# A change to a kernel

A Trainium2 kernel in Tile for eight cores. Each change is traced through the code before it is run; then its result is given, and at the end why.

## The inputs

From the reference program:

~~~python
kernel_name = 'mk_recurrent_d2_jaxref_r8_aeaab0'
~~~

The reference program's inputs, by name, type and shape, before any split over the cores:

~~~text
L0_attn_hidden_states: bfloat16 [2, 512, 256]
L0_attn_Wq: bfloat16 [256, 256]
L0_attn_Wk: bfloat16 [256, 64]
L0_attn_Wv: bfloat16 [256, 64]
L0_attn_Wo: bfloat16 [256, 256]
L0_ffn_w_gate_up: bfloat16 [2048, 256]
L0_ffn_w_down: bfloat16 [256, 1024]
L1_attn_W_in: bfloat16 [768, 256]
L1_attn_b_in: bfloat16 [768]
L1_attn_W_out: bfloat16 [256, 256]
L1_attn_b_out: bfloat16 [256]
L1_ffn_router_w: bfloat16 [256, 8]
L1_ffn_gate_w: bfloat16 [8, 256, 512]
L1_ffn_up_w: bfloat16 [8, 256, 512]
L1_ffn_down_w: bfloat16 [8, 512, 256]
~~~

## The kernel

This version passes the check below.

~~~python
import numpy as np
import ml_dtypes
from concourse import mybir
import concourse.bass as bass
from concourse.libnrt import ArmIdentity
from concourse.kernels.custom_comms.operand import get_peer_info
BF = mybir.dt.bfloat16
F32 = mybir.dt.float32
F16 = mybir.dt.float16
U32 = mybir.dt.uint32
ALU = mybir.AluOpType
AX = mybir.AxisListType
ACTF = mybir.ActivationFunctionType
ENG = mybir.EngineType
THETA = 10000.0
def input_shard_spec():
    return {"L0_attn_hidden_states": ("core_a", None, None)}
def _rank0_routes():
    arms = [ArmIdentity(k, n=512) for k in range(512)]
    at = {(a.node_id_4, a.logical): a for a in arms}
    chip = lambda a: (a.node_id_4, a.logical - a.logical % 8)
    peers = [get_peer_info(a.pa, at[chip(a)].pa) for a in arms]
    total = {}
    for a, p in zip(arms, peers):
        total.setdefault(chip(a), [0, 0])[a.logical % 8 // 4] += 3 * p.peer_dma_mask.bit_count()
    return [(p, total[chip(a)]) for a, p in zip(arms, peers)]
def _tables():
    f0 = 1.0 / THETA ** (np.arange(0, 8, 2, dtype=np.float32) / 8.0)
    pos = np.arange(512, dtype=np.float32)
    ang = pos[:, None] * np.repeat(f0, 2)[None, :]
    sg8 = np.where(np.arange(8) % 2 == 0, -1.0, 1.0)[None, :]
    cs0 = np.concatenate([np.cos(ang), np.ones((512, 8)), np.sin(ang) * sg8], axis=1).astype(np.float32)
    f1 = 1.0 / THETA ** (np.arange(0, 128, 2, dtype=np.float32) / 128.0)
    a1 = pos[:, None] * np.repeat(f1, 2)[None, :]
    c1, s1 = np.cos(a1), np.sin(a1) * np.where(np.arange(128) % 2 == 0, -1.0, 1.0)[None, :]
    own = np.zeros((8, 128, 4 * 128 + 8), np.float32)
    for r in range(8):
        t = slice((r % 4) * 128, (r % 4) * 128 + 128)
        own[r, :, 0:128] = c1[t].T
        own[r, :, 128:256] = s1[t].T
        own[r, :, 256:384] = c1[t]
        own[r, :, 384:512] = s1[t]
        own[r, :, 512 + (r // 4) * 4: 516 + (r // 4) * 4] = 1.0
    cst = np.zeros((128, 128 + 8), np.float32)
    cst[:, 0:128] = np.eye(128)
    cst[:, 128:136] = np.arange(8)[None, :]
    bf = ml_dtypes.bfloat16
    return cs0, own.reshape(8 * 128, 520).astype(bf), cst.astype(bf)
def kernel(tc, ins, outs):
    nc = tc.nc
    V, A, G, T, S = nc.vector, nc.scalar, nc.gpsimd, nc.tensor, nc.sync
    cs0_np, own_np, cst_np = _tables()
    cs0_d = nc.inline_tensor(cs0_np, name="cs0_tab")
    own_d = nc.inline_tensor(own_np, name="own_tab")
    cst_d = nc.inline_tensor(cst_np, name="cst_tab")
    x = ins["L0_attn_hidden_states"][:, :, :].rearrange("b s d -> (b s) d")
    out = outs[0]
    with tc.sbuf_pool(name="c", bufs=1) as cp, tc.sbuf_pool(name="w", bufs=2) as wp, \
            tc.psum_pool(name="ps", bufs=1) as pp, \
            tc.manual_schedule(engines={ENG.PE, ENG.Activation, ENG.DVE, ENG.Pool, ENG.SP}):
        bank = {"S": 4, "T": 3, "mo": 1}
        def ps(tag, shape, dt=F32):
            return pp.tile(shape, dt, name=tag, tag=tag, bufs=bank[tag])
        pidp = T.partition_id()
        dum = cp.tile([128, 8], F32, name="dum")
        V.memset(dum[:], 0.0)
        A.activation(dum[:, 0:4], dum[:, 4:8], ACTF.Exp)
        xb = cp.tile([128, 4, 256], BF, name="xb")
        S.dma_start(out=xb[:], in_=x.rearrange("(a p) d -> p a d", p=128))
        xT = cp.tile([128, 2, 512], BF, name="xT")
        S.dma_start_transpose(out=xT[:], in_=x)
        wkv = cp.tile([128, 2, 160], BF, name="wkv")
        wq = cp.tile([128, 2, 384], BF, name="wq")
        A.dma_start(out=wkv[:, :, 0:64], in_=ins["L0_attn_Wk"].rearrange("(k p) c -> p k c", p=128))
        A.dma_start(out=wkv[:, :, 96:160], in_=ins["L0_attn_Wv"].rearrange("(k p) c -> p k c", p=128))
        A.dma_start(out=wq[:, :, 0:256], in_=ins["L0_attn_Wq"].rearrange("(k p) c -> p k c", p=128))
        cst = cp.tile([128, 136], BF, name="cst")
        S.dma_start(out=cst[:], in_=cst_d[:, :])
        rpk = cp.tile([128, 4, 24], F32, name="rpk")
        S.dma_start(out=rpk[:], in_=cs0_d[:, :].rearrange("(a p) c -> p a c", p=128))
        wguT = cp.tile([128, 2, 2048], BF, name="wguT")
        wgu = ins["L0_ffn_w_gate_up"]
        for c in range(2):
            for g in (0, 1024):
                S.dma_start_transpose(out=wguT[:, :, g + c * 512:g + c * 512 + 512], in_=wgu[g + c * 512:g + c * 512 + 512, :])
        wdT = cp.tile([128, 8, 256], BF, name="wdT")
        S.dma_start_transpose(out=wdT[:], in_=ins["L0_ffn_w_down"][:, :])
        winT = cp.tile([128, 2, 768], BF, name="winT")
        S.dma_start_transpose(out=winT[:], in_=ins["L1_attn_W_in"][:, :])
        woT = cp.tile([128, 2, 256], BF, name="woT")
        S.dma_start_transpose(out=woT[:], in_=ins["L1_attn_W_out"][:, :])
        wo = cp.tile([128, 2, 256], BF, name="wo")
        S.dma_start(out=wo[:], in_=ins["L0_attn_Wo"].rearrange("(k p) c -> p k c", p=128))
        bpad = cp.tile([128, 1024 + 128], BF, name="bpad")
        S.dma_start(out=bpad[:, 0:768], in_=ins["L1_attn_b_in"].rearrange("(o n) -> o n", o=1).broadcast_to([128, 768]))
        S.dma_start(out=bpad[:, 768:1024], in_=ins["L1_attn_b_out"].rearrange("(o n) -> o n", o=1).broadcast_to([128, 256]))
        rw = cp.tile([128, 2, 8], BF, name="rw")
        S.dma_start(out=rw[:], in_=ins["L1_ffn_router_w"].rearrange("(k p) e -> p k e", p=128))
        pids = S.partition_id()
        own = cp.tile([128, 520], BF, name="own")
        S.dma_start(out=own[:], in_=own_d[bass.ds(pids * 128, 128), :])
        gw = [cp.tile([128, 2, 512], BF, name=f"gw{e}") for e in range(8)]
        uw = [cp.tile([128, 2, 512], BF, name=f"uw{e}") for e in range(8)]
        dw = [cp.tile([128, 4, 256], BF, name=f"dw{e}") for e in range(8)]
        for e in range(8):
            S.dma_start(out=gw[e][:], in_=ins["L1_ffn_gate_w"][e].rearrange("(k p) i -> p k i", p=128))
            S.dma_start(out=uw[e][:], in_=ins["L1_ffn_up_w"][e].rearrange("(k p) i -> p k i", p=128))
            S.dma_start(out=dw[e][:], in_=ins["L1_ffn_down_w"][e].rearrange("(k p) i -> p k i", p=128))
        idb = cst[:, 0:128]
        mhalf = cp.tile([128, 4], F32, name="mhalf")
        V.memset(mhalf[:], -0.5)
        meanw = cp.tile([128, 128], BF, name="meanw")
        V.memset(meanw[:], 1.0 / 256)
        zz = cp.tile([128, 512], BF, name="zz")
        V.memset(zz[:], 1.0)
        onesb = cp.tile([128, 128], BF, name="onesb")
        V.memset(onesb[:], 1.0 / 128)
        kx = cp.tile([128, 16, 64], BF, name="kx")
        V.memset(kx[:], 0.0)
        V.memset(kx[:, :, 48:49], 1.0)
        negm = cp.tile([128, 8, 128], BF, name="negm")
        V.memset(negm[:], 0.0)
        qx = cp.tile([128, 2, 4, 2, 64], BF, name="qx")
        G.memset(qx[:], 0.0)
        ve = cp.tile([128, 4, 4, 33], BF, name="ve")
        G.memset(ve[:], 1.0)
        every = [cp.tile([128, 4, 256], BF, name=f"every{h}") for h in range(2)]
        pidv = V.partition_id()
        own_v = pidv % 4
        def warm(n, tag):
            wt = ps(tag, [128, 512])
            for _ in range(n):
                T.matmul(wt[:], lhsT=meanw[:], rhs=zz[:], start=True, stop=True)
        warm(6, "S")
        for w, lo, n in ((wkv, 64, 4), (wq, 256, 16)):
            for o in range(2):
                G.tensor_copy(w[:, :, lo + o:lo + n * 8:2].rearrange("p k (h d) -> p k h d", d=4),
                              w[:, :, 0:n * 16].rearrange("p k (h d) -> p k h d", d=16)[:, :, :, 1 - o:8:2])
        ssq = cp.tile([128, 4], F32, name="ssq")
        for i in range(4):
            sqd = wp.tile([128, 256], BF, name=f"sqd{i % 2}")
            if i % 2:
                A.activation(sqd[:], xb[:, i, :], ACTF.Square, scale=1.0 / 16, accum_out=ssq[:, i:i + 1])
            else:
                V.scalar_tensor_tensor(out=sqd[:], in0=xb[:, i, :], scalar=1.0 / 256, in1=xb[:, i, :], op0=ALU.mult, op1=ALU.mult, accum_out=ssq[:, i:i + 1])
        xo = cp.tile([128, 256], BF, name="xo")
        V.tensor_copy(xo[:].unsqueeze(1), xb[:, bass.ds(own_v, 1), :])
        mps = ps("mo", [128, 4])
        for i in range(4):
            for k in range(2):
                T.matmul(mps[:, i:i + 1], lhsT=xT[:, k, i * 128:(i + 1) * 128], rhs=meanw[:, 0:1], start=k == 0, stop=k == 1)
        csk = ps("S", [128, 160])
        for k in range(2):
            T.matmul(csk[:], lhsT=meanw[:], rhs=wkv[:, k, :], start=k == 0, stop=k == 1)
        kvp = [ps("T", [128, 2, 160]) for _ in range(2)]
        for i in range(4):
            for k in range(2):
                T.matmul(kvp[i // 2][:, i % 2, :], lhsT=xT[:, k, i * 128:(i + 1) * 128], rhs=wkv[:, k, :], start=k == 0, stop=k == 1)
        csq, qps = ps("S", [128, 384]), ps("S", [128, 384])
        for o, z in ((csq, lambda k: meanw[:]), (qps, lambda k: xT[:, k, bass.ds((pidp % 4) * 128, 128)])):
            for vp in range(2):
                for at, lo, n in ((vp * 192, vp * 128, 128), (vp * 192 + 128, 256 + vp * 64, 64)):
                    for k in range(2):
                        T.matmul(o[:, at:at + n], lhsT=z(k), rhs=wq[:, k, lo:lo + n], start=k == 0, stop=k == 1)
        warm(8, "S")
        cs = cp.tile([128, 160], F32, name="cs")
        A.activation(cs[:], csk[:], ACTF.Copy, scale=256.0)
        vr = cp.tile([128, 4, 64], F32, name="vr")
        for i in range(2):
            A.copy(vr[:, i * 2:i * 2 + 2, :], kvp[i][:, :, 96:160])
        cq = cp.tile([128, 384], F32, name="cq")
        A.activation(cq[:], csq[:], ACTF.Copy, scale=256.0)
        sc = cp.tile([128, 4, 2], F32, name="sc")
        rs, nmr = sc[:, :, 0], sc[:, :, 1]
        nm = cp.tile([128, 4], F32, name="nm")
        V.tensor_scalar(out=nm[:], in0=mps[:], scalar1=-1.0, scalar2=None, op0=ALU.mult)
        m2 = cp.tile([128, 4], F32, name="m2")
        V.scalar_tensor_tensor(out=m2[:], in0=nm[:], scalar=-1.0, in1=nm[:], op0=ALU.mult, op1=ALU.mult)
        var = cp.tile([128, 4], F32, name="var")
        V.scalar_tensor_tensor(out=var[:], in0=ssq[:], scalar=1e-5, in1=m2[:], op0=ALU.add, op1=ALU.add)
        G.tensor_tensor(out=rs, in0=var[:], in1=mhalf[:], op=ALU.pow)
        nmo = cp.tile([128, 1], F32, name="nmo")
        V.tensor_copy(nmo[:], nm[:, bass.ds(own_v, 1)])
        kvu = cp.tile([128, 4, 96], F32, name="kvu")
        def fold(i):
            V.scalar_tensor_tensor(out=kvu[:, i, :], in0=cs[:, 0:96], scalar=nm[:, i:i + 1], in1=kvp[i // 2][:, i % 2, 0:96], op0=ALU.mult, op1=ALU.add)
        for i in range(4):
            fold(i)
        rk = cp.tile([128, 4, 24], F32, name="rk")
        V.tensor_tensor(out=rk[:], in0=rpk[:], in1=rs.unsqueeze(2).broadcast_to([128, 4, 24]), op=ALU.mult)
        V.tensor_tensor(out=nmr, in0=nm[:], in1=rs, op=ALU.mult)
        rq = cp.tile([128, 24], F32, name="rq")
        V.tensor_scalar(out=rq[:].unsqueeze(1), in0=rk[:, bass.ds(own_v, 1), :], scalar1=0.25, scalar2=None, op0=ALU.mult)
        own2 = cp.tile([128, 2], F32, name="own2")
        V.tensor_copy(own2[:].unsqueeze(1), sc[:, bass.ds(own_v, 1), :])
        xn = cp.tile([128, 256], F32, name="xn")
        xh = cp.tile([128, 2, 256], BF, name="xh")
        G.tensor_scalar(out=xn[:], in0=xo[:], scalar1=own2[:, 0:1], scalar2=own2[:, 1:2], op0=ALU.mult, op1=ALU.add)
        A.activation(xh[:, 0, :], xo[:], ACTF.Identity, scale=own2[:, 0:1], bias=own2[:, 1:2])
        G.tensor_tensor(out=xh[:, 1, :], in0=xn[:], in1=xh[:, 0, :], op=ALU.subtract)
        xhT = cp.tile([128, 4, 128], BF, name="xhT")
        xhp = ps("mo", [128, 4, 128], BF)
        def xhTr(u):
            for k in range(2):
                T.transpose(xhp[:, u * 2 + k, :], xh[:, u, k * 128:(k + 1) * 128], idb)
            A.copy(xhT[:, u * 2:u * 2 + 2, :], xhp[:, u * 2:u * 2 + 2, :])
        kn = cp.tile([128, 4, 4, 16], F32, name="kn")
        ks = cp.tile([128, 4, 4, 8], F32, name="ks")
        qn = cp.tile([128, 16, 16], F32, name="qn")
        qs = cp.tile([128, 16, 8], F32, name="qs")
        qu = cp.tile([128, 384], F32, name="qu")
        knf = kn[:].rearrange("p t v d -> p (t v) d")
        qxf = qx[:].rearrange("p a j u c -> p (a j) (u c)")
        qv = [qn[:, vp * 8:vp * 8 + 8, :].rearrange("p (u j) d -> p j u d", u=2) for vp in range(2)]
        half = [slice(0, 8), slice(8, 16)]
        def q_fold(vp):
            o = vp * 192
            V.scalar_tensor_tensor(out=qu[:, o:o + 192], in0=cq[:, o:o + 192], scalar=nmo[:], in1=qps[:, o:o + 192], op0=ALU.mult, op1=ALU.add)
        def q_rot(vp, E):
            o, hs = vp * 192, half[vp]
            E.tensor_tensor(out=qn[:, hs, :], in0=qu[:, o:o + 128].rearrange("p (h d) -> p h d", d=16), in1=rq[:, 0:16].unsqueeze(1).broadcast_to([128, 8, 16]), op=ALU.mult)
            E.tensor_tensor(out=qs[:, hs, :], in0=qu[:, o + 128:o + 192].rearrange("p (h d) -> p h d", d=8), in1=rq[:, 16:24].unsqueeze(1).broadcast_to([128, 8, 8]), op=ALU.mult)
        def q_add(vp, E):
            hs = half[vp]
            E.tensor_tensor(out=qn[:, hs, 0:8], in0=qn[:, hs, 0:8], in1=qs[:, hs, :], op=ALU.add)
        def q_lo(vp, E):
            E.tensor_tensor(out=qx[:, vp, :, :, 16:32], in0=qv[vp], in1=qx[:, vp, :, :, 0:16], op=ALU.subtract)
        V.tensor_tensor(out=kn[:], in0=kvu[:, :, 0:64].rearrange("p t (v d) -> p t v d", d=16), in1=rk[:, :, 0:16].unsqueeze(2).broadcast_to([128, 4, 4, 16]), op=ALU.mult)
        V.tensor_tensor(out=ks[:], in0=kvu[:, :, 64:96].rearrange("p t (v d) -> p t v d", d=8), in1=rk[:, :, 16:24].unsqueeze(2).broadcast_to([128, 4, 4, 8]), op=ALU.mult)
        q_fold(0)
        V.tensor_tensor(out=kn[:, :, :, 0:8], in0=kn[:, :, :, 0:8], in1=ks[:], op=ALU.add)
        xhTr(0)
        A.copy(kx[:, :, 0:16], knf)
        xhTr(1)
        G.tensor_copy(kx[:, :, 16:32], kx[:, :, 0:16])
        q_rot(0, V)
        q_add(0, V)
        V.tensor_tensor(out=kx[:, :, 32:48], in0=knf, in1=kx[:, :, 0:16], op=ALU.subtract)
        V.tensor_copy(qx[:, 0, :, :, 0:16], qv[0])
        A.copy(qx[:, 0, :, :, 32:48], qv[0])
        q_lo(0, V)
        q_fold(1)
        q_rot(1, V)
        vn = cp.tile([128, 4, 64], F32, name="vn")
        G.tensor_tensor(out=vn[:], in0=cs[:, 96:160].unsqueeze(1).broadcast_to([128, 4, 64]), in1=nm[:].unsqueeze(2).broadcast_to([128, 4, 64]), op=ALU.mult)
        G.tensor_tensor(out=vn[:], in0=vn[:], in1=vr[:], op=ALU.add)
        G.tensor_tensor(out=vn[:], in0=vn[:], in1=rs.unsqueeze(2).broadcast_to([128, 4, 64]), op=ALU.mult)
        vv = vn[:].rearrange("p t (v d) -> p t v d", v=4)
        G.tensor_copy(ve[:, :, :, 0:16], vv)
        G.tensor_tensor(out=ve[:, :, :, 16:32], in0=vv, in1=ve[:, :, :, 0:16], op=ALU.subtract)
        h0 = cp.tile([128, 2, 8, 128], BF, name="h0")
        fg, fth = {}, {}
        def ffn(c, part=None, quarter=None):
            if (part != 1 and quarter is None) or quarter == 0:
                fg[c] = ps("S" if c > 1 else "T", [128, 4, 128])
            for s in range(4):
                if (part is not None and s // 2 != part) or (quarter is not None and s != quarter):
                    continue
                o = (s // 2) * 1024 + (c * 2 + s % 2) * 128
                for u in range(4):
                    T.matmul(fg[c][:, s, :], lhsT=wguT[:, u % 2, o:o + 128], rhs=xhT[:, u, :], start=u == 0, stop=u == 3)
        def ffn_half(c, u):
            if u == 0:
                fg[c] = ps("T", [128, 4, 128])
            for s in range(4):
                o = (s // 2) * 1024 + (c * 2 + s % 2) * 128
                for k in range(2):
                    T.matmul(fg[c][:, s, :], lhsT=wguT[:, k, o:o + 128], rhs=xhT[:, u * 2 + k, :], start=u + k + s == 0, stop=u + k + s == 5)
        def ffn_act(c):
            th = wp.tile([128, 2, 128], F32, name="th", bufs=4)
            A.activation(th[:], fg[c][:, 0:2, :], ACTF.Tanh, scale=0.5)
            gs = None
            if c < 3:
                gs = wp.tile([128, 2, 128], F32, name="gs", bufs=4)
                A.copy(gs[:], fg[c][:, 0:2, :])
            fth[c] = th, gs
        def ffn_mul(c):
            th, gs = fth[c]
            V.scalar_tensor_tensor(out=th[:], in0=th[:], scalar=1.0, in1=fg[c][:, 2:4, :], op0=ALU.add, op1=ALU.mult)
            hf = wp.tile([128, 2, 128], F32, name="hf")
            cc = slice(c * 2, c * 2 + 2)
            E = G if c < 3 else V
            E.tensor_tensor(out=hf[:], in0=gs[:] if c < 3 else fg[c][:, 0:2, :], in1=th[:], op=ALU.mult)
            G.tensor_copy(h0[:, 0, cc, :], hf[:])
            G.tensor_tensor(out=h0[:, 1, cc, :], in0=hf[:], in1=h0[:, 0, cc, :], op=ALU.subtract)
        kT = cp.tile([128, 2, 512], BF, name="kT")
        kxf = kx[:].rearrange("p (t v) c -> p t (v c)", v=4)
        qT = cp.tile([128, 8, 128], BF, name="qT")
        q2 = cp.tile([128, 8, 128], BF, name="q2")
        atT = cp.tile([128, 2, 2, 128], BF, name="atT")
        rc = cp.tile([128, 16], F32, name="rc")
        af = cp.tile([128, 16, 16], F32, name="af")
        ao = cp.tile([128, 16, 16], F32, name="ao")
        ah = cp.tile([128, 2, 2, 128], BF, name="ah")
        sS, opsT, pT = {}, {}, {}
        mo = [None]
        def strip(u):
            return slice(64 * u, 64 * u + 64)
        def kTr(vp, cp_):
            ktp = ps("S", [128, 512], BF)
            for t in range(4):
                T.transpose(ktp[:, t * 128:(t + 1) * 128], kxf[:, t, vp * 128:(vp + 1) * 128], idb)
            cp_(kT[:, vp, :], ktp[:])
        qtp = {}
        def qTr(vp, cp_):
            qtp[vp] = ps("S", [128, 4, 128], BF)
            for j in range(4):
                T.transpose(qtp[vp][:, j, :], qxf[:, vp * 4 + j, :], idb)
            if cp_ is not None:
                qTc(vp, cp_)
        def qTc(vp, cp_):
            cp_(qT[:, vp * 4:vp * 4 + 4, :], qtp[vp][:])
        def Smm(w):
            if w > 7:
                return
            for u in range(2):
                sS[w, u] = ps("S", [128, 512])
                T.matmul(sS[w, u][:], lhsT=qT[strip(u), w, :], rhs=kT[strip(u), w // 4, :], start=True, stop=True, tile_position=(64 * u, 0))
        def mx(w, u):
            if w > 7:
                return
            V.tensor_reduce(out=negm[:, w, 64 * u + 48:64 * u + 49], in_=sS[w, u][:], axis=AX.X, op=ALU.max, negate=True)
        def aug(w):
            if w > 7:
                return
            if mo[0] is None:
                mo[0] = ps("mo", [128, 512])
            mp = mo[0][:, 384:512] if w < 6 else ps("S", [128, 128])[:]
            T.matmul(mp, lhsT=idb, rhs=qT[:, w, :], start=True, stop=False)
            T.matmul(mp, lhsT=negm[:, w, :], rhs=idb, start=False, stop=True)
            A.copy(q2[:, w, :], mp)
        sT = {}
        def st(w):
            if w > 7:
                return
            sT[w] = [ps("T", [128, 4, 128]) for _ in range(2)]
            for t in range(4):
                for u in range(2):
                    T.matmul(sT[w][u][:, t, :], lhsT=kT[strip(u), w // 4, t * 128:(t + 1) * 128], rhs=q2[strip(u), w, :], start=True, stop=True, tile_position=(64 * u, 0))
        def ex(w, u):
            pT[w, u] = wp.tile([128, 4, 128], F16, name="pT", tag="pT", bufs=6)
            A.activation(pT[w, u][:], sT[w][u][:], ACTF.Exp)
        def pv(w):
            if w < 0:
                return
            vp, j = w // 4, w % 4
            if j == 0:
                opsT[vp] = mo[0][:, 0:264].rearrange("p (h c) -> p h c", c=33)
            if w == 7:
                opsT[2] = ps("S", [128, 2, 33])
            for u in range(2):
                o = opsT[2][:, u, :] if w == 7 else opsT[vp][:, j * 2 + u, :]
                for t in range(4):
                    T.matmul(o, lhsT=pT[w, u][:, t, :], rhs=ve[:, t, vp * 2 + u, :], start=t == 0, stop=t == 3)
        def norm(g):
            vp, j0, j1 = ((0, 0, 4), (1, 0, 3), (1, 3, 4))[g]
            n = (j1 - j0) * 2
            o = opsT[g][:, 0:n, :]
            hs = slice(vp * 8 + j0 * 2, vp * 8 + j1 * 2)
            V.reciprocal(rc[:, hs], o[:, :, 32])
            yield
            V.tensor_reduce(out=ao[:, hs, :], in_=o[:, :, 0:32].rearrange("p h (s d) -> p h d s", s=2), axis=AX.X, op=ALU.add)
            yield
            E = V
            jud = lambda t: t.rearrange("p (u j d) -> p j u d", j=4, d=16)[:, j0:j1]
            avf = jud(af[:, vp * 8:vp * 8 + 8, :].rearrange("p h d -> p (h d)"))
            E.tensor_tensor(out=avf, in0=ao[:, hs, :].rearrange("p (j u) d -> p j u d", u=2), in1=rc[:, hs].rearrange("p (j u) -> p j u", u=2).unsqueeze(3).broadcast_to([128, j1 - j0, 2, 16]), op=ALU.mult)
            yield
            E.tensor_copy(jud(ah[:, vp, 0, :]), avf)
            yield
            E.tensor_tensor(out=jud(ah[:, vp, 1, :]), in0=avf, in1=jud(ah[:, vp, 0, :]), op=ALU.subtract)
            yield
        def normT(vp):
            tp = ps("S", [128, 2, 128], BF)
            for u in range(2):
                T.transpose(tp[:, u, :], ah[:, vp, u, :], idb)
            V.tensor_copy(atT[:, vp], tp[:])
        f0 = [None]
        def down(c):
            if c == 0:
                f0[0] = ps("S", [128, 256])
            for b in (c * 2, c * 2 + 1):
                for u in range(2):
                    T.matmul(f0[0][:], lhsT=h0[:, u, b, :], rhs=wdT[:, b, :], start=u + b == 0, stop=u == 1 and b == 7)
        ffn_half(0, 0)
        kTr(0, A.copy)
        ffn_half(1, 0)
        qTr(0, V.tensor_copy)
        q_add(1, V)
        ffn_half(0, 1)
        ffn_act(0)
        A.copy(qx[:, 1, :, :, 0:16], qv[1])
        q_lo(1, G)
        A.copy(qx[:, 1, :, :, 32:48], qv[1])
        Smm(0)
        Smm(1)
        ffn_half(1, 1)
        ffn_act(1)
        mx(0, 0)
        ffn_mul(0)
        mx(0, 1)
        aug(0)
        kTr(1, A.copy)
        mx(1, 0)
        ffn_mul(1)
        mx(1, 1)
        ffn(2, quarter=0)
        st(0)
        Smm(2)
        ex(0, 0)
        qTr(1, None)
        aug(1)
        qTc(1, A.copy)
        ffn(2, quarter=1)
        quarters = {0: ((2, 2),), 1: ((2, 3),), 2: ((3, 0),), 3: ((3, 1),), 4: ((3, 2),), 5: ((3, 3),)}
        for w in range(8):
            mx(w + 2, 0)
            mx(w + 2, 1)
            if w == 2:
                ffn_mul(2)
            if w:
                ex(w, 0)
                pv(w - 1)
                aug(w + 1)
            for c, q in quarters.get(w, ()):
                ffn(c, quarter=q)
            Smm(w + 3)
            st(w + 1)
            ex(w, 1)
            if w == 1:
                ffn_act(2)
            if w == 4:
                n0 = norm(0)
                next(n0)
                next(n0)
            if w == 5:
                for _ in n0:
                    pass
            if w == 6:
                ffn_act(3)
                ffn_mul(3)
                down(0)
                normT(0)
        down(1)
        pv(7)
        n1, n2 = norm(1), norm(2)
        for n in (n1, n1, n1, n2, n1, n2, n1, n2, n2, n2):
            next(n)
        down(2)
        down(3)
        A.activation(dum[:, 0:4], dum[:, 4:8], ACTF.Silu)
        s0 = ps("S", [128, 256])
        for u in range(2):
            T.matmul(s0[:], lhsT=atT[:, 0, u, :], rhs=wo[:, 0, :], start=u == 0, stop=False)
        g0 = cp.tile([128, 256], F32, name="g0")
        A.activation(g0[:], f0[0][:], ACTF.Silu, scale=0.5)
        normT(1)
        for u in range(2):
            T.matmul(s0[:], lhsT=atT[:, 1, u, :], rhs=wo[:, 1, :], start=False, stop=u == 1)
        warm(10, "S")
        x1 = cp.tile([128, 256], F32, name="x1")
        V.tensor_tensor(out=x1[:], in0=s0[:], in1=g0[:], op=ALU.mult)
        sm1 = cp.tile([128, 1], F32, name="sm1")
        V.scalar_tensor_tensor(out=x1[:], in0=x1[:], scalar=1.0, in1=xo[:], op0=ALU.mult, op1=ALU.add, accum_out=sm1[:])
        sq1 = cp.tile([128, 256], BF, name="sq1")
        ss1 = cp.tile([128, 1], F32, name="ss1")
        A.activation(sq1[:], x1[:], ACTF.Square, scale=1.0 / 16, accum_out=ss1[:])
        nm1 = cp.tile([128, 1], F32, name="nm1")
        V.tensor_scalar(out=nm1[:], in0=sm1[:], scalar1=-1.0 / 256, scalar2=None, op0=ALU.mult)
        m21 = cp.tile([128, 1], F32, name="m21")
        V.tensor_scalar(out=m21[:], in0=nm1[:], scalar1=nm1[:], scalar2=-1e-5, op0=ALU.mult, op1=ALU.add)
        rs1 = cp.tile([128, 1], F32, name="rs1")
        V.tensor_tensor(out=rs1[:], in0=ss1[:], in1=m21[:], op=ALU.subtract)
        G.tensor_tensor(out=rs1[:], in0=rs1[:], in1=mhalf[:, 0:1], op=ALU.pow)
        xn1 = cp.tile([128, 256], BF, name="xn1")
        x1T = cp.tile([128, 2, 128], BF, name="x1T")
        t1 = [ps("S", [128, 128], BF), ps("T", [128, 128], BF)]
        for k in range(2):
            kk = slice(k * 128, k * 128 + 128)
            V.tensor_scalar(out=xn1[:, kk], in0=x1[:, kk], scalar1=nm1[:], scalar2=rs1[:], op0=ALU.add, op1=ALU.mult)
            T.transpose(t1[k][:], xn1[:, kk], idb)
        A.copy(x1T[:, 0, :], t1[0][:])
        V.tensor_copy(x1T[:, 1, :], t1[1][:])
        xnf = cp.tile([128, 256], F32, name="xnf")
        V.tensor_scalar(out=xnf[:], in0=x1[:], scalar1=nm1[:], scalar2=rs1[:], op0=ALU.add, op1=ALU.mult)
        xl1 = cp.tile([128, 256], BF, name="xl1")
        V.tensor_tensor(out=xl1[:], in0=xnf[:], in1=xn1[:], op=ALU.subtract)
        l1T = cp.tile([128, 2, 128], BF, name="l1T")
        acc = cp.tile([128, 256], F32, name="acc")
        mk = cp.tile([128, 8], F32, name="mk")
        gps, ups, hhs = {}, {}, {}
        def GU(e):
            gps[e], ups[e] = ps("S", [128, 4, 128]), ps("T", [128, 4, 128])
            for p, w in ((gps[e], gw[e]), (ups[e], uw[e])):
                for b in range(4):
                    for k in range(2):
                        T.matmul(p[:, b, :], lhsT=w[:, k, b * 128:(b + 1) * 128], rhs=x1T[:, k, :], start=k == 0, stop=k == 1)
            sg = wp.tile([128, 4, 128], BF, name="sg1")
            A.activation(sg[:], gps[e][:], ACTF.Silu)
            hhs[e] = wp.tile([128, 4, 128], BF, name="hh")
            V.tensor_tensor(out=hhs[e][:], in0=ups[e][:], in1=sg[:], op=ALU.mult)
        dop = {}
        def D(e):
            dop[e] = ps("S", [128, 256])
            for b in range(4):
                T.matmul(dop[e][:], lhsT=hhs[e][:, b, :], rhs=dw[e][:, b, :], start=b == 0, stop=b == 3)
        def ACC(e):
            if e == 0:
                V.tensor_scalar(out=acc[:], in0=dop[e][:], scalar1=mk[:, 0:1], scalar2=None, op0=ALU.mult)
            else:
                V.scalar_tensor_tensor(out=acc[:], in0=dop[e][:], scalar=mk[:, e:e + 1], in1=acc[:], op0=ALU.mult, op1=ALU.add)
        for h in range(2):
            G.memset(every[h][:], 0.0)
        GU(0)
        t2 = ps("T", [128, 2, 128], BF)
        for k in range(2):
            T.transpose(t2[:, k, :], xl1[:, k * 128:(k + 1) * 128], idb)
        V.tensor_copy(l1T[:], t2[:])
        kv = ps("mo", [128, 512])
        for k in range(2):
            T.matmul(kv[:], lhsT=x1T[:, k, :], rhs=winT[:, k, 256:768], start=k == 0, stop=False)
        T.matmul(kv[:], lhsT=onesb[:], rhs=bpad[:, 256:768], start=False, stop=True)
        lg = ps("T", [128, 8])
        for u, z in enumerate((x1T, l1T)):
            for k in range(2):
                T.matmul(lg[:], lhsT=z[:, k, :], rhs=rw[:, k, :], start=u + k == 0, stop=u + k == 2)
        lgs = cp.tile([128, 8], F32, name="lgs")
        V.tensor_copy(lgs[:], lg[:])
        mxv = cp.tile([128, 8], F32, name="mxv")
        V.max(out=mxv[:], in_=lgs[:])
        mi = cp.tile([128, 8], U32, name="mi")
        V.max_index(out=mi[:], in_max=mxv[:], in_values=lgs[:])
        mif = cp.tile([128, 1], F32, name="mif")
        V.tensor_copy(mif[:], mi[:, 0:1])
        pr = cp.tile([128, 1], F32, name="pr")
        A.activation(pr[:], mxv[:, 0:1], ACTF.Tanh, scale=0.5)
        ksq = cp.tile([128, 256], BF, name="ksq")
        ss = cp.tile([128, 1], F32, name="ss")
        A.activation(ksq[:], kv[:, 0:256], ACTF.Square, accum_out=ss[:])
        vt = cp.tile([128, 256], BF, name="vt")
        A.copy(vt[:], kv[:, 256:512])
        wb = cp.tile([128, 1], BF, name="wb")
        G.tensor_scalar(out=ss[:], in0=ss[:], scalar1=1e-24, scalar2=None, op0=ALU.max)
        G.tensor_tensor(out=wb[:], in0=ss[:], in1=mhalf[:, 0:1], op=ALU.pow)
        GU(1)
        V.tensor_scalar(out=pr[:], in0=pr[:], scalar1=0.5, scalar2=0.5, op0=ALU.mult, op1=ALU.add)
        V.tensor_scalar(out=mk[:], in0=cst[:, 128:136], scalar1=mif[:], scalar2=pr[:], op0=ALU.is_equal, op1=ALU.mult)
        D(0)
        vs = cp.tile([128, 128], BF, name="vs")
        vc = cp.tile([128, 128], BF, name="vc")
        G.tensor_tensor(out=vs[:], in0=vt[:, 0:128], in1=own[:, 384:512], op=ALU.mult)
        G.tensor_tensor(out=vc[:], in0=vt[:, 0:128], in1=own[:, 256:384], op=ALU.mult)
        p1 = cp.tile([128, 256], BF, name="p1")
        p2 = cp.tile([128, 128], BF, name="p2")
        ACC(0)
        GU(2)
        V.tensor_tensor(out=p1[:, 128:256], in0=kv[:, 128:256], in1=vt[:, 128:256], op=ALU.mult)
        V.tensor_tensor(out=p2[:, 0:128:2], in0=kv[:, 1:128:2], in1=vs[:, 0:128:2], op=ALU.mult)
        V.tensor_tensor(out=p2[:, 1:128:2], in0=kv[:, 0:128:2], in1=vs[:, 1:128:2], op=ALU.mult)
        V.tensor_tensor(out=p1[:, 0:128], in0=kv[:, 0:128], in1=vc[:], op=ALU.mult)
        D(1)
        ACC(1)
        wqs = cp.tile([128, 2, 128], BF, name="wqs")
        G.tensor_copy(wqs[:, :, 0:128:2], winT[:, :, 1:128:2])
        G.tensor_copy(wqs[:, :, 1:128:2], winT[:, :, 0:128:2])
        G.tensor_copy(bpad[:, 1024:1152:2], bpad[:, 1:128:2])
        G.tensor_copy(bpad[:, 1025:1152:2], bpad[:, 0:128:2])
        GU(3)
        D(2)
        aps = ps("mo", [128, 2])
        T.matmul(aps[:, 0:1], lhsT=p1[:, 0:128], rhs=wb[:], start=True, stop=False)
        T.matmul(aps[:, 0:1], lhsT=p2[:], rhs=wb[:], start=False, stop=True)
        T.matmul(aps[:, 1:2], lhsT=p1[:, 128:256], rhs=wb[:], start=True, stop=True)
        am = cp.tile([128, 2], F32, name="am")
        V.tensor_copy(am[:], aps[:])
        aall = cp.tile([128, 8, 2], F32, name="aall")
        with tc.collective(replica_groups=[list(range(8))], shared_outs=[aall[:]], sems=1) as cc:
            (recv,) = cc.sems
            inc = cc.remote_dma_broadcast_einops(aall[:], am[:], remote_sem=recv, repeat="R p f -> S p R f")
            cc.wait_inc(recv, inc, acquire=[aall[:]])
        ACC(2)
        GU(4)
        D(3)
        ACC(3)
        qq = ps("T", [128, 3, 128])
        for i, (w, b) in enumerate(((lambda k: winT[:, k, 0:128], bpad[:, 0:128]), (lambda k: winT[:, k, 128:256], bpad[:, 128:256]), (lambda k: wqs[:, k, :], bpad[:, 1024:1152]))):
            for k in range(2):
                T.matmul(qq[:, i, :], lhsT=w(k), rhs=x1T[:, k, :], start=k == 0, stop=False)
            T.matmul(qq[:, i, :], lhsT=b, rhs=onesb[:], start=False, stop=True)
        qr = cp.tile([128, 2, 128], BF, name="qr")
        qt = cp.tile([128, 2, 128], BF, name="qt")
        V.tensor_tensor(out=qt[:, 0, :], in0=qq[:, 0, :], in1=own[:, 0:128], op=ALU.mult)
        V.tensor_tensor(out=qt[:, 1, :], in0=qq[:, 2, :], in1=own[:, 128:256], op=ALU.mult)
        A.copy(qr[:, 1, :], qq[:, 1, :])
        V.tensor_tensor(out=qr[:, 0, :], in0=qt[:, 0, :], in1=qt[:, 1, :], op=ALU.add)
        asum = cp.tile([128, 2], F32, name="asum")
        atmp = cp.tile([128, 8, 2], F32, name="atmp")
        G.tensor_tensor(out=atmp[:], in0=aall[:], in1=own[:, 512:520].unsqueeze(2).broadcast_to([128, 8, 2]), op=ALU.mult)
        G.tensor_tensor(out=atmp[:, 0:4, :], in0=atmp[:, 0:4, :], in1=atmp[:, 4:8, :], op=ALU.add)
        G.tensor_tensor(out=atmp[:, 0:2, :], in0=atmp[:, 0:2, :], in1=atmp[:, 2:4, :], op=ALU.add)
        G.tensor_tensor(out=asum[:], in0=atmp[:, 0, :], in1=atmp[:, 1, :], op=ALU.add)
        qa = cp.tile([128, 2, 128], BF, name="qa")
        for k in range(2):
            G.tensor_scalar(out=qa[:, k, :], in0=qr[:, k, :], scalar1=asum[:, k:k + 1], scalar2=None, op0=ALU.mult)
        GU(5)
        D(4)
        ACC(4)
        GU(6)
        D(5)
        ACC(5)
        yp = ps("mo", [128, 256])
        T.matmul(yp[:], lhsT=idb, rhs=xn1[:], start=True, stop=False)
        T.matmul(yp[:], lhsT=onesb[:], rhs=bpad[:, 768:1024], start=False, stop=False)
        for k in range(2):
            T.matmul(yp[:], lhsT=qa[:, k, :], rhs=woT[:, k, :], start=False, stop=k == 1)
        D(6)
        ACC(6)
        hl, gl, ul = [], [], []
        for h in range(2):
            gl.append(ps("S", [128, 2, 128]))
            ul.append(ps("T", [128, 2, 128]))
            for p, w in ((gl[h], gw[7]), (ul[h], uw[7])):
                for b in range(2):
                    bb = h * 2 + b
                    for k in range(2):
                        T.matmul(p[:, b, :], lhsT=w[:, k, bb * 128:(bb + 1) * 128], rhs=x1T[:, k, :], start=k == 0, stop=k == 1)
            sg = wp.tile([128, 2, 128], BF, name="sgl")
            A.activation(sg[:], gl[h][:], ACTF.Silu)
            hl.append(wp.tile([128, 2, 128], BF, name="hl"))
            V.tensor_tensor(out=hl[h][:], in0=ul[h][:], in1=sg[:], op=ALU.mult)
            if h == 0:
                base = cp.tile([128, 256], F32, name="base")
                gp = cp.tile([128, 256], F32, name="gp")
                A.activation(gp[:], acc[:], ACTF.Silu)
            bc = slice(h * 128, h * 128 + 128)
            V.tensor_tensor(out=base[:, bc], in0=yp[:, bc], in1=gp[:, bc], op=ALU.mult)
            G.tensor_tensor(out=base[:, bc], in0=base[:, bc], in1=x1[:, bc], op=ALU.add)
        cols = [slice(0, 64), slice(64, 160), slice(160, 256)]
        dl = [ps("S", [128, c.stop - c.start]) for c in cols]
        for h in range(2):
            for c in range(3):
                for b in (h * 2, h * 2 + 1):
                    T.matmul(dl[c][:], lhsT=hl[h][:, b % 2, :], rhs=dw[7][:, b, cols[c]], start=b == 0, stop=b == 3)
        g1 = [cp.tile([128, c.stop - c.start], F32, name=f"g1{c.start}") for c in cols]
        fin = [cp.tile([128, c.stop - c.start], F32, name=f"fin{c.start}") for c in cols]
        res = cp.tile([128, 256], BF, name="res")
        for c in range(3):
            A.activation(g1[c][:], dl[c][:], ACTF.Silu, scale=mk[:, 7:8])
        for c, r in ((0, None), (1, 0), (2, 1), (None, 2)):
            if c is not None:
                V.tensor_tensor(out=fin[c][:], in0=yp[:, cols[c]], in1=g1[c][:], op=ALU.mult)
            if r is not None:
                V.tensor_tensor(out=res[:, cols[r]], in0=fin[r][:], in1=base[:, cols[r]], op=ALU.add)
        to0 = _rank0_routes()
        ov = out.rearrange("b s d -> (b s) d").rearrange("(r p) f -> p r f", p=128)
        A.dma_start(out=ov[:, 0, :], in_=res[:])
        with tc.collective(replica_groups=[list(range(8))], shared_outs=[every[0][:], every[1][:]], sems=2) as cc:
            for arm in tc.SwitchCoreId([ENG.Pool]):
                r = arm.logical % 8
                peer, total = to0[int(arm)]
                for c in range(3):
                    cc.remote_dma(every[r // 4][:, r % 4, cols[c]], res[:, cols[c]], remote_sem=cc.sems[r // 4], pid=peer.peer_pid, routing_id=peer.peer_routing_id, dma_engine_mask=peer.peer_dma_mask)
                if r == 0:
                    for h in range(2):
                        cc.wait_inc(cc.sems[h], total[h], acquire=[every[h][:]])
        S.dma_start(out=ov[:, 1:4, :], in_=every[0][:, 1:4, :])
        S.dma_start(out=ov[:, 4:8, :], in_=every[1][:])
~~~

## The check

Each version is built for the chip and then run in the instruction-level simulator with its race detector on. The run must end, and the outputs must be finite and agree with the reference within bounds. A version can fail by a data race, a semaphore race, a deadlock, NaN or inf, wrong values, a read of memory that it has not written, or a refusal by the build. The simulator fills memory that was never written with NaN and refuses most reads of bytes that still belong to an earlier tile. Tile gives a tile its slot at its first write; tiles of one tag take their slots in the order in which the code first writes them, while other ready work may be reordered; a deadlock over slots is found when the kernel is built. The race detector takes semaphore waits and drains, with what follows from them, as order. Queue order serves between TensorE's matmuls and transposes, except in the row-tile case below; on another engine it does not order a compute instruction's write after an earlier compute instruction's read, whatever the distance. It also counts as data races, when nothing orders them, two engines on one PSUM bank and 32-partition quadrant, reads included; two matmuls from different row tiles of one tiling mode into one bank and quadrant; and two Pool instructions in which different Q7 cores both read or both write the same 16 partitions, the cores being counted from each operand's start partition. A wait on an engine's compute instruction covers its earlier compute instructions. Most reads of SBUF or PSUM bytes last written under another tensor's name are refused, padding included.

## Change 1, to the kernel above

~~~diff
--- before.py
+++ after.py
@@ -410,17 +410,24 @@
         ex(0, 0)
         qTr(1, None)
         aug(1)
-        qTc(1, A.copy)
         ffn(2, quarter=1)
         quarters = {0: ((2, 2),), 1: ((2, 3),), 2: ((3, 0),), 3: ((3, 1),), 4: ((3, 2),), 5: ((3, 3),)}
         for w in range(8):
             mx(w + 2, 0)
-            mx(w + 2, 1)
+            if w != 4:
+                mx(w + 2, 1)
+            if w == 0:
+                qTc(1, V.tensor_copy)
             if w == 2:
                 ffn_mul(2)
             if w:
                 ex(w, 0)
                 pv(w - 1)
+                if w == 4:
+                    n0 = norm(0)
+                    next(n0)
+                    next(n0)
+                    mx(6, 1)
                 aug(w + 1)
             for c, q in quarters.get(w, ()):
                 ffn(c, quarter=q)
@@ -429,32 +436,28 @@
             ex(w, 1)
             if w == 1:
                 ffn_act(2)
-            if w == 4:
-                n0 = norm(0)
-                next(n0)
-                next(n0)
             if w == 5:
                 for _ in n0:
                     pass
             if w == 6:
+                normT(0)
                 ffn_act(3)
                 ffn_mul(3)
                 down(0)
-                normT(0)
         down(1)
         pv(7)
         n1, n2 = norm(1), norm(2)
         for n in (n1, n1, n1, n2, n1, n2, n1, n2, n2, n2):
             next(n)
         down(2)
-        down(3)
         A.activation(dum[:, 0:4], dum[:, 4:8], ACTF.Silu)
         s0 = ps("S", [128, 256])
         for u in range(2):
             T.matmul(s0[:], lhsT=atT[:, 0, u, :], rhs=wo[:, 0, :], start=u == 0, stop=False)
         g0 = cp.tile([128, 256], F32, name="g0")
+        normT(1)
+        down(3)
         A.activation(g0[:], f0[0][:], ACTF.Silu, scale=0.5)
-        normT(1)
         for u in range(2):
             T.matmul(s0[:], lhsT=atT[:, 1, u, :], rhs=wo[:, 1, :], start=False, stop=u == 1)
         warm(10, "S")
~~~

### Trace

1. The hunks in order.
 - `qTc(1, A.copy)` leaves the lines before the loop. `qTc(1, V.tensor_copy)` enters trip w=0, after both `mx(2, ·)`. It touches `qtp[1]` (tag S) and `qT[:, 4:8, :]`.
 - In trip 4, `mx(6, 1)` moves behind `pv(3)` and the first two `next(n0)`, all ahead of `aug(5)`. It touches `sS[6,1]` (S), `negm`, `opsT[0]` in the `mo` bank, `rc` and `ao`.
 - The old `n0` block after `ex(4, 1)` goes.
 - In trip 6, `normT(0)` moves ahead of `ffn_act(3)`, `ffn_mul(3)` and `down(0)`. Its S tile is now first written before `f0`.
 - `normT(1)` and `down(3)` now follow the first half of `s0`, and the `g0` activation follows them. They touch S tiles, `atT` and `h0`.

2. Operands of the new copy. `V.tensor_copy` reads `qtp[1]`, bf16 in PSUM, and writes bf16 in SBUF. The Trainium skill's PSUM page lets VectorE read any dtype there at an element-aligned address. Shapes are `[128, 4, 128]` on both sides. The operand is legal.

3. Is `qT[:, 4:8]` written before its readers? Its first reader is `Smm(4)`, reached as `Smm(w + 3)` at w=1. Another is `aug(4)`, at w=3. The copy sits in w=0, so both come later in program order and depend on its write. Trip 0 itself runs `Smm(3)` and `st(1)`, which use `qT` or `q2` at indices 3 and 1, below 4. No reader precedes the write.

4. Can holding `qtp[1]` longer block the four S slots? The S order here is ktp1, fg2, s20, s21, qtp1, s30, s31, s40, s41, fg3, s50, s51, s60, s61, s70, s71, aug6, aug7. When `Smm(3)` comes, fg2, s20, s21 and qtp1 may hold all four. s30 and s31 need the slots freed by `mx(2,0)` and `mx(2,1)`. Those lead the VectorE queue in w=0 and need only `Smm(2)`, which PE has already passed. `qTc` behind them needs `qTr(1)`, also earlier on PE than `Smm(3)`. At w=1, s40 and s41 need two of qtp1, s30 and s31; qtp1 is freed in w=0, and `mx(3,0)` and `mx(3,1)` lead that trip. No cycle forms.

5. Does ScalarE lose something it needed? Its queue was `ex(0,0)`, the `q2` copy for `aug(1)`, the `qT` copy, `ex(0,1)`. Without the `qT` copy nothing else changes there. `qx[:, 1]` is produced by ScalarE and GpSimd before `qTr(1)`, unchanged.

6. Trip 4 and `mx(6, 1)`. Is the maximum dropped or late for any w? For w=0..3 `mx(w + 2, 1)` stays. For w=4 the guard skips it and the nested block issues `mx(6, 1)`. For w=5 it is `mx(7, 1)`; w=6 and 7 return at once. `aug(6)` runs at w=5, after `negm[:, 6, 112]` is written. All eight windows keep both maxima.

7. S slots in trip 4 with s61 held longer. fg3 occupies one slot from w=2 to w=6. The other three carry s50, s51, s60, then s61 on s50's, s70 on s51's and s71 on s60's. s50 and s51 were read in w=3 by `mx(5, ·)`, and s60 by `mx(6,0)` at the head of w=4. Thus `Smm(7)` does not wait for s61. Even if it did, `mx(6,1)` waits for `Smm(6)` and for `norm(0)`, which waits for `pv(3)`; `Smm(6)` and `pv(3)` are both ahead of `Smm(7)` on PE.

8. The `mo` bank in trip 4. `norm(0)` reads `mo[0][:, 0:264]` on VectorE; `aug` writes columns 384:512 by PE and ScalarE copies them out. Could VectorE's read meet ScalarE's copy of `aug(4)`, issued in w=3? Tile serializes same-bank accesses of two engines within a tensor. `pv(3)` writes the bank after that copy, and `norm(0)` needs `pv(3)`, so copy, matmul and read form a chain. `aug(5)` is later in program order and waits for the two VectorE reads; its own ScalarE copy follows the matmul. The order holds on both sides.

9. Values in that bank. Is `opsT[0]` complete when read? `pv(0)` to `pv(3)` run at w=1..4, so j=0..3 are all written. `pv(4)` at w=5 reuses columns 0:264 as `opsT[1]`. The only two PSUM reads of `norm(0)`, the reciprocal and the reduce, are the two `next` calls of w=4. `aug(5)`'s `start=True` clears bits of the bank, not data, per the Trainium skill's PSUM page, and every `pv` group is finished by then. The remaining generator steps at w=5 use SBUF only. The numbers survive.

10. PE waiting on VectorE in trip 4. `aug(5)` waits for `norm(0)`, which waits for `pv(3)`, `pT[3, ·]` and thus `ex(3,1)` from w=3. VectorE's preceding entry `mx(6,0)` waits for `Smm(6)` of w=3. Everything points backward.

11. Trip 6. `ah[:, 0]` is complete from w=5, so the transposes of `normT(0)` have their source. Its S tile can take s71's slot, freed by `mx(7,1)` at w=5; fg3, aug6 and aug7 hold the rest. `f0` then takes aug6's, freed by ScalarE's `q2` copy. On VectorE the `atT` copy now precedes `ffn_mul(3)`. It waits on PE past `st(7)`, which needs the `q2` copy of `aug(7)` and T slots freed by `ex(5,1)` and `ex(6,0)`, all issued earlier.

12. The tail. S then takes `opsT[2]`, `s0` and tp1, beside `f0`: four tiles for four slots. aug7, tp0 and fg3 free the three others, by earlier ScalarE and VectorE work. `warm(10)` needs a fifth, freed by `norm(2)` or by tp1's copy, both ahead of it. PE does `s0` first half, `normT(1)`, `down(3)`, `s0` second half. `normT(1)` needs `ah[:, 1]` from `norm(1)` and `norm(2)`, already queued on VectorE.

13. Accumulation in the tail. `f0` starts at `u + b == 0` and ends in `down(3)`; `s0` starts with `atT[:, 0]` and ends after `down(3)`. They occupy separate banks, so neither clears the other's bits, nor do tp1's transposes. `g0` is issued after `down(3)` in the text, so it reads all eight blocks. `x1` follows `s0` and `g0`. Would `g0` placed before `down(3)` have been the fault here? The printed line comes after, so the sum is whole.

14. Weighing. The riskiest new access is `norm(0)`'s VectorE read of the `mo` bank between `pv(3)` and `aug(5)`; the program order of `pv(3)`, `next(n0)`, `aug(w + 1)` with bank-level dependencies closes it. No open slot cycle, missing write or changed sum remains, so the forecast is a pass.

Verdict before the run: it passes the check (chance of passing: 93 in 100).

### Result

The version passed the check.

## Why change 1 passed

A near version read memory that it had not written, or went out of bounds:

~~~text
concourse.bass_interp.WorkerFailure: Worker process crashed during simulation: 1 (exit code 1), 2 (exit code 1), 3 (exit code 1), 4 (exit code 1), 5 (exit code 1), 6 (exit code 1), 7 (exit code 1), 8 (exit code 1)
Worker 1 raised RuntimeError: Attempt to read data for psum tensor mo_436 (id: 18) accessed memory that's potentially conflicting with
- mo_320 (line 63, id: 9)
(The other workers' errors are in this exception's `raised`, and on stderr.)
~~~

From that version to this one:

~~~diff
--- before.py
+++ after.py
@@ -415,9 +415,6 @@
         for w in range(8):
             mx(w + 2, 0)
-            if w == 4:
-                n0 = norm(0)
-                next(n0)
-                next(n0)
-            mx(w + 2, 1)
+            if w != 4:
+                mx(w + 2, 1)
             if w == 0:
                 qTc(1, V.tensor_copy)
@@ -427,4 +424,9 @@
                 ex(w, 0)
                 pv(w - 1)
+                if w == 4:
+                    n0 = norm(0)
+                    next(n0)
+                    next(n0)
+                    mx(6, 1)
                 aug(w + 1)
             for c, q in quarters.get(w, ()):
~~~

The change moves `norm(0)`'s two PSUM reads, `V.reciprocal` and `V.tensor_reduce`, ahead of `aug(5)` in trip 4. The easy place to break is completeness. `norm(0)` reads all eight heads, columns 0:264 of `mo[0]`, and the last two, columns 198:264, are written only by `pv(3)`, which is `pv(w - 1)` at w=4. In this version `pv(w - 1)` stands before `n0 = norm(0)` and its two `next(n0)`, so every column has been written under this tile's name.

The near version issued the two `next(n0)` at the top of trip 4, before `pv(3)`. Its message says a read for `mo_436` met bytes of `mo_320`. The message names no instruction; the likely pair is the reciprocal and the tile `xhp`, an earlier `mo` tile of 1024 bytes per partition. The reciprocal's column for head 6 is 230, byte 920, inside it; the other earlier `mo` tile, `mps`, has only 16 bytes. The rule comes from the stated check and the message: most reads of bytes that still belong to an earlier tile are refused.

`mx(6, 1)` follows the reads but still precedes `aug(6)` in trip 5, so no maximum is missing. `aug(5)` is traced after both reads, so Tile's bank tracking orders it behind them.

The trace in hindsight. The forecast was right. Step 9 decided it: `pv(0)` to `pv(3)` run in trips 1 to 4, and the two reads follow `pv(3)`, which is exactly what the near version lacked. Step 8 supplied the bank order on both sides, and step 6 accounted for both maxima of all eight windows, sixteen in all. The recount agrees: eight heads of 33 columns make 264, `negm` column 64 + 48 is 112, and after trip 4 the S slots hold fg3, s61, s70 and s71, which fits step 11. The pass settles, for the build and the simulator, the slot questions of steps 4, 7, 11 and 12 and the bank conflict asked in step 8. Behaviour on a chip was not run.

To carry over. When a reader of a PSUM tile filled piece by piece is moved earlier, list the call that writes its last piece and check that it is still traced before the first read. A generator such as `norm` reads at its `next` calls, not where it is created.
